# A change to a kernel

A Trainium2 kernel in raw Bass. Each change is traced through the code before it is run; then its result is given, and at the end why.

## The inputs

From the reference program:

~~~python
kernel_name = 'mk_xattn_ffn_d1_seqx_r8_e52e14'
~~~

The reference program's inputs, by name, type and shape:

~~~text
x: float32 [32, 56, 128]
ctx_1024: float32 [32, 1500, 128]
L0_xattn_Wq: float32 [128, 128]
L0_xattn_Wk: float32 [128, 128]
L0_xattn_Wv: float32 [128, 128]
L0_xattn_gru_wih: float32 [384, 128]
L0_xattn_gru_whh: float32 [384, 128]
L0_xattn_gru_bih: float32 [384]
L0_xattn_gru_bhh: float32 [384]
L0_xattn_slot_norm_w: float32 [128]
L0_xattn_input_norm_w: float32 [128]
L0_ffn_router_w: float32 [8, 128]
L0_ffn_w1: float32 [8, 512, 128]
L0_ffn_w2: float32 [8, 128, 512]
~~~

## The kernel

This version passes the check below. Parts that the changes do not touch are left out, as marked.

~~~python
from contextlib import ExitStack
import numpy as np
import concourse.bass as bass
from concourse import mybir
from concourse.alu_op_type import AluOpType as ALU
ACT = mybir.ActivationFunctionType
F32, F16 = mybir.dt.float32, mybir.dt.float16
AX_X = mybir.AxisListType.X
BATCH, SLOTS, D = 32, 56, 128
TOKENS = 1500
TP = 125
TPE = TP + 1
CHUNKS = TOKENS // TP
HALF = CHUNKS // 2
HI, LO = 0, 1
ITERS = 3
PAIR = 8
NPAIR = BATCH // PAIR
GROUP = 2
NG = PAIR // GROUP
GW = GROUP * SLOTS
PW = PAIR * SLOTS
ROWS = 2 * SLOTS
RT = PW // ROWS
STEPS = ITERS * PAIR
GSTEPS = ITERS * NG
RAW = 3
BANK = 512
TILE_TURNS = 2 * BANK // D
CTILES = 2 * CHUNKS // TILE_TURNS
EXPERTS, HIDDEN = 8, 512
HC = HIDDEN // D
CH = EXPERTS * HC
DOWN_LAG = CTILES
HRING = 4
PADW = PW + D - ROWS
WTILES = EXPERTS
SCALE = float(D) ** -0.5
CTX_UP, QK_UP, ATTN_UP, W_UP = 64.0, 64.0, 2.0 ** 15, 64.0
EPS_RMS, EPS_ATTN, EPS_LN = 1e-6, 1e-6, 1e-5
DMA = 16
XDMA_ROWS = 112
def slot_attention_moe(nc, x, ctx, wq, wk, wv, wih, whh, bih, bhh, slot_w, input_w, router, w1, w2, out):
    with ExitStack() as stack:
        def sb(name, shape, dt=F32):
            return stack.enter_context(nc.sbuf_tensor(name, shape, dt))
        def psum(name, shape):
            return stack.enter_context(nc.psum_tensor(name, shape, F32))
        def sem(name):
            return stack.enter_context(nc.semaphore(name))
        ctx_raw = sb("ctx_raw", [128, RAW, CHUNKS, D])
        ctx_rows = sb("ctx_rows", [128, PAIR, 2, CHUNKS, D], F16)
        ctx_cols = sb("ctx_cols", [128, PAIR, 2, CHUNKS, D], F16)
        ssq = sb("ssq", [128, 2, CHUNKS])
        ctx_ms = sb("ctx_ms", [128, 2, CHUNKS])
        ctx_rstd = sb("ctx_rstd", [128, 2, CHUNKS])
        soft = sb("soft", [128, 4, CHUNKS, SLOTS])
        attn = sb("attn", [128, 3, 2, CHUNKS, SLOTS], F16)
        top = sb("top", [128, 2, CHUNKS])
        rden = sb("rden", [128, 2, CHUNKS])
        h = sb("h", [128, NG, GW])
        q_rows = sb("q_rows", [GW, D])
        qk = sb("qk", [128, NG, 2, GW], F16)
        h_sq = sb("h_sq", [128, GW])
        h_ms = sb("h_ms", [GW, 1])
        h_rstd = sb("h_rstd", [GW, 1])
        first_ms = sb("first_ms", [GW, NG])
        first_rstd = sb("first_rstd", [GW, NG])
        z_gate = sb("z_gate", [128, 2, GW])
        zh = sb("zh", [128, 2, GW])
        inv_sum = sb("inv_sum", [128, GW])
        upd = sb("upd", [128, GW])
        gates = sb("gates", [128, 2 * GW])
        npre = sb("npre", [128, GW])
        x_in = sb("x_in", [ROWS, RT, D])
        acc = sb("acc", [ROWS, RT, D])
        normed = sb("normed", [ROWS, RT, D])
        stats = sb("stats", [ROWS, RT, 6])
        mv = sb("mv", [ROWS, RT, 2])
        row_var = sb("row_var", [ROWS, RT])
        row_rstd = sb("row_rstd", [ROWS, RT])
        ycols = sb("ycols", [128, PW])
        ycols16 = sb("ycols16", [128, 2, PW], F16)
        hidden = sb("hidden", [128, HRING, 2, PADW], F16)
        w1_t = sb("w1_t", [128, 2, EXPERTS, HIDDEN], F16)
        w2_t = sb("w2_t", [128, 2, EXPERTS, HIDDEN], F16)
        router_raw = sb("router_raw", [EXPERTS, D])
        router_t = sb("router_t", [128, EXPERTS])
        early = soft[:, :, :, :].rearrange("p r c k -> p (r c k)")
        stage = early[:, 0:2 * HC * D].rearrange("p (s c d) -> p s c d", s=2, c=HC)
        gru_raw = early[:, 2 * HC * D:2 * HC * D + 6 * D].rearrange("p (g d) -> p g d", d=D)
# ... lines 92 to 122 left out
        mix = sb("mix", [ROWS, RT, EXPERTS])
        score_ps = psum("score_ps", [128, 4, 512])
        upd_ps = psum("upd_ps", [128, 2, 512])
        gru_ps = psum("gru_ps", [128, 2, 512])
        Q_COLS, QT_COLS, SSQ_COL = slice(0, D), slice(D, D + GW), slice(D + GW, D + GW + 1)
# ... lines 128 to 139 left out
        scores_ready, max_ready, shift_ready = sem("scores_ready"), sem("max_ready"), sem("shift_ready")
        exp_ready, den_ready, rden_ready = sem("exp_ready"), sem("den_ready"), sem("rden_ready")
        den_scaled, inv_ready, r_ghn_ready = sem("den_scaled"), sem("inv_ready"), sem("r_ghn_ready")
        soft_ready, attn_hi_ready, attn_ready = sem("soft_ready"), sem("attn_hi_ready"), sem("attn_ready")
        upd_ready, upd_normed = sem("upd_ready"), sem("upd_normed")
# ... lines 145 to 163 left out
        LN_PER = 3
        LNT_PER = 2 * RT
        assert NG == RT and GW == ROWS
        def ln_tile(t):
            return RT + t + 1
        def tile_done_at(n):
            t, rest = divmod(n - LAG - GROUP - 1, GROUP)
            t -= GSTEPS - NG
            return t if 0 <= t < RT and rest == 0 else None
        def nth(i, per, n):
            return i * per + n
        def wait(eng, semaphore, value):
            eng.wait_ge(semaphore, value)
        def wait_reuse(eng, semaphore, i, per, n):
            if n >= 1:
                eng.wait_ge(semaphore, nth(i, per, n))
        class Chain:
            def __init__(self, eng, semaphore):
                self.eng, self.semaphore, self.base, self.count = eng, semaphore, 0, 0
            def enter(self, base):
                self.base, self.count = base, 0
            def link(self, ins):
                self.count += 1
                ins.then_inc(self.semaphore, 1)
                self.eng.wait_ge(self.semaphore, self.base + self.count)
        PRODUCTS = ((HI, HI), (HI, LO), (LO, HI))
        LAST = GSTEPS - 1
        FIRST_TILES = (RT - 1) * ROWS
        def gate_bank(gs):
            return score_ps[:, 0] if gs == LAST else gru_ps[:, 0]
        LAG = 3
        PREP = PAIR + 2
        EARLY = 2
        QUERIES_AT, TURN_Q_AT = 5 * HC + 1, 6 * HC + 3
        def early_at(n):
            b, rest = divmod(n - STEPS, GROUP)
            return b if 0 <= b < EARLY and rest == 0 else None
        ROUNDS = STEPS + LAG + 1
        def gates_at(n):
            gs, rest = divmod(n - LAG - 1, GROUP)
            return gs if 0 <= gs < GSTEPS and rest == 0 else None
        def slots_at(n):
            return gates_at(n - 1)
        def queries_at(n):
            m, rest = divmod(n + 2, GROUP)
            return m if rest == 0 and NG <= m < GSTEPS else None
        def up_home(n):
            return (score_ps if n % 4 < 2 else upd_ps)[:, n % 2, 0:PW]
        def cand_home(gs):
            return upd_ps[:, gs % 2, 2 * GW:3 * GW]
        def z_cand_home(gs):
            return upd_ps[:, gs % 2, 3 * GW:4 * GW]
        def squares(b):
            return ctx_cols[0:TP, b].rearrange("p h c d -> p (h c d)").bitcast(F32)\
                .rearrange("p (c d) -> p c d", c=CHUNKS)
        def cols_tile(b, t):
            flat = ctx_cols[:, b].rearrange("p h c d -> p (h c d)").bitcast(F32)
            return flat[:, t * BANK:(t + 1) * BANK]
        def raw_uses(b):
            return len(range(b % RAW, PAIR, RAW))
        def batch_of(i, b):
            return i * PAIR + b
        block = stack.enter_context(nc.Block())
        @block.sync
        def _(sp):
            def load_ctx(j, b):
                r = b % RAW
                src = ctx[batch_of(j, b):batch_of(j, b) + 1].rearrange("o (p c) d -> p (o c) d", c=CHUNKS)
                if b >= RAW:
                    wait(sp, rows_ready, nth(j, PAIR, b - RAW + 1))
                elif j > 0:
                    wait(sp, rows_ready, nth(j, PAIR, b + RAW * (raw_uses(b) - 1) + 1 - PAIR))
                sp.dma_start(ctx_raw[0:XDMA_ROWS, r], src[0:XDMA_ROWS]).then_inc(ctx_loaded[r], DMA)
                sp.dma_start(ctx_raw[XDMA_ROWS:TP, r], src[XDMA_ROWS:TP]).then_inc(ctx_loaded[r], DMA)
            def turn_ctx(j, b):
                wait(sp, rows_ready, nth(j, PAIR, b + 1))
                sp.dma_start(ctx_cols[:, b].rearrange("p h c d -> p (h c) d"),
                             ctx_rows[:, b].rearrange("p h c d -> p (h c d)"), transpose=True)\
                    .then_inc(cols_turned[b], DMA)
            def rows_of(t, j):
                return t[j * PAIR:(j + 1) * PAIR].rearrange("(t b) k d -> (b k) t d", b=2)
            load_ctx(0, 0)
            sp.dma_start(x_in[:], rows_of(x, 0)).then_inc(x_loaded, DMA)
# ... lines 247 to 262 left out
            def load_weights(t):
                if t >= 2:
                    sp.wait_ge(wtile_turned, t - 1)
                if t < WTILES:
                    src = w1[t].rearrange("(c p) d -> p c d", p=128)
                else:
                    src = w2[t - WTILES].rearrange("d (c p) -> d c p", p=128)
                sp.dma_start(stage[:, t % 2], src).then_inc(stage_loaded[t % 2], DMA)
# ... lines 271 to 277 left out
            def body(i, more):
                if more:
                    for b in range(RAW):
                        load_ctx(i + 1, b)
                    wait(sp, x1_ready, nth(i, RT, RT))
                    sp.dma_start(x_in[:], rows_of(x, i + 1)).then_inc(x_loaded, DMA)
                    for b in range(PAIR):
                        if b + RAW < PAIR:
                            load_ctx(i + 1, b + RAW)
                        turn_ctx(i + 1, b)
                wait(sp, mixed, nth(i, EXPERTS, EXPERTS))
                sp.dma_start(rows_of(out, i), acc[:]).then_inc(out_stored, DMA)
# ... lines 290 to 294 left out
        def _(pe):
# ... lines 296 to 308 left out
            def turn_normed(n):
                wait(pe, normed_ready, n)
                for t in range(RT):
                    mm = pe.transpose(gru_ps[:, 1, t * ROWS:(t + 1) * ROWS], normed[:, t, :],
                                      ident[0:ROWS, 0:ROWS])
                mm.then_inc(normed_turned, RT)
            def turn_slots(i, t):
                wait(pe, h_ready, nth(i, GSTEPS, GSTEPS - NG + t + 1))
                wait_reuse(pe, x1_ready, i, RT, t)
                pe.transpose(gru_ps[0:ROWS, 1, t * D:(t + 1) * D], h[:, t, :], ident[:, :]).then_inc(h_turned, 1)
            def turn_ffn_input(i, t):
                if t == 0:
                    wait(pe, shift_ready, nth(i, STEPS, STEPS))
                wait(pe, normed_ready, nth(i, LNT_PER, ln_tile(t)))
                home = score_ps[:, 2, 0:ROWS] if t == RT - 1 else score_ps[:, 3, t * ROWS:(t + 1) * ROWS]
                pe.transpose(home, normed[:, t, :], ident[0:ROWS, 0:ROWS]).then_inc(normed_turned, 1)
            def queries(i, m):
                g = m % NG
                wait(pe, h_squared, nth(i, GSTEPS, m + 1))
                wait_reuse(pe, qk_ready, i, GSTEPS, m)
                pe.matmul(gru_ps[0:GW, 1, SSQ_COL], h_sq[:, :], ones[:, 0:1], start=True, stop=True)
                pe.matmul(gru_ps[0:GW, 1, Q_COLS], h[:, g, :], wqk[:, :], start=True, stop=True).then_inc(q_mm, 1)
            def first_queries(i):
                wait(pe, h_squared, nth(i, GSTEPS, NG))
                for m in range(NG):
                    pe.matmul(gru_ps[0:GW, 0, m:m + 1], ycols[:, m * GW:(m + 1) * GW], ones[:, 0:1], start=True, stop=True)
                for m in range(NG):
                    mm = pe.matmul(gru_ps[0:GW, 1, m * D:(m + 1) * D], h[:, m, :], wqk[:, :], start=True, stop=True)
                mm.then_inc(q_mm, NG)
            def turn_first_q(i):
                wait(pe, q_ready, nth(i, GSTEPS, NG))
                for m in range(NG):
                    mm = pe.transpose(gru_ps[:, 0, m * GW:(m + 1) * GW], normed[:, m, :], ident[0:GW, 0:GW])
                mm.then_inc(q_turned, NG)
            def turn_q(i, m):
                wait(pe, q_ready, nth(i, GSTEPS, m + 1))
                pe.transpose(gru_ps[:, 1, QT_COLS], q_rows[:, :], ident[0:GW, 0:GW]).then_inc(q_turned, 1)
            def scores(i, s):
# ... lines 347 to 355 left out
                if s >= 3:
                    wait(pe, rden_ready, nth(i, STEPS, s - 2))
                else:
                    wait_reuse(pe, shift_ready, i, STEPS, s - 1)
                for c in range(CHUNKS):
                    o = (c % HALF) * SLOTS
                    for n, (cp, qp) in enumerate(PRODUCTS):
                        mm = pe.matmul(score_ps[:, 2 * (s % 2) + c // HALF, o:o + SLOTS], ctx_cols[:, b, cp, c, :],
                                       qk[:, g, qp, (b % GROUP) * SLOTS:(b % GROUP + 1) * SLOTS],
                                       start=(n == 0), stop=(n == 2))
                mm.then_inc(scores_ready, 1)
            def update_hi(i, s):
                b, gs = s % PAIR, s // GROUP
                wait(pe, attn_hi_ready, nth(i, STEPS, s + 1))
                if s % GROUP == 0:
                    wait_reuse(pe, h_ready, i, GSTEPS, gs - 1)
                o = (b % GROUP) * SLOTS
                for c in range(CHUNKS):
                    for cp in (HI, LO):
                        pe.matmul(upd_ps[:, gs % 2, o:o + SLOTS], ctx_rows[0:TPE, b, cp, c, :],
                                  attn[0:TPE, s % 3, HI, c, :], start=(s % GROUP == 0 and c == 0 and cp == HI),
                                  stop=False, skip_group_check=True)
                for c in range(CHUNKS):
                    pe.matmul(upd_ps[:, gs % 2, GW + o:GW + o + SLOTS], ones16[0:TPE, :], attn[0:TPE, s % 3, HI, c, :],
                              start=False, stop=False, skip_group_check=True)
            def update_lo(i, s):
                b, gs = s % PAIR, s // GROUP
                wait(pe, attn_ready, nth(i, STEPS, s + 1))
                o = (b % GROUP) * SLOTS
                for c in range(CHUNKS):
                    pe.matmul(upd_ps[:, gs % 2, o:o + SLOTS], ctx_rows[0:TPE, b, HI, c, :],
                              attn[0:TPE, s % 3, LO, c, :], start=False, stop=(c == CHUNKS - 1), skip_group_check=True)
                for c in range(CHUNKS):
                    mm = pe.matmul(upd_ps[:, gs % 2, GW + o:GW + o + SLOTS], ones16[0:TPE, :],
                                   attn[0:TPE, s % 3, LO, c, :], start=False, stop=(c == CHUNKS - 1),
                                   skip_group_check=True)
                mm.then_inc(upd_ready, 1)
            GATE_COLS = [slice(k * GW, (k + 1) * GW) for k in range(4)]
            def gates_of_slots(i, gs):
                if gs == LAST:
                    wait(pe, shift_ready, nth(i, STEPS, STEPS - 1))
                else:
                    wait_reuse(pe, npre_ready, i, GSTEPS, gs)
                for part in range(3):
                    cols = GATE_COLS[part if part < 2 else 3]
                    mm = pe.matmul(gate_bank(gs)[:, cols], wh_t[:, part * D:(part + 1) * D], h[:, gs % NG, :],
                                   start=(part == 0), stop=(part == 2), skip_group_check=True)
                mm.then_inc(last_ghn_mm if gs == LAST else ghn_mm, 1)
            def gates_of_updates(i, gs):
                wait(pe, upd_normed, nth(i, GSTEPS, gs + 1))
                if gs == LAST:
                    wait(pe, last_ghn_ready, nth(i, 1, 1))
                else:
                    wait(pe, ghn_ready, nth(i, LAST, gs + 1))
                for part in range(3):
                    mm = pe.matmul(gate_bank(gs)[:, GATE_COLS[part]], wx_t[:, part * D:(part + 1) * D], upd[:, :],
                                   start=False, stop=True, skip_group_check=True)
                mm.then_inc(gates_mm, 1)
            def up(i, n):
                e, c = divmod(n, HC)
                wait_reuse(pe, hid_ready, i, CH, n - 3)
                for k, (wp, yp) in enumerate(PRODUCTS):
                    mm = pe.matmul(up_home(n), w1_t[:, wp, e, c * D:(c + 1) * D], ycols16[:, yp, :],
                                   start=(k == 0), stop=(k == 2))
                mm.then_inc(up_ready, 1)
            def down(i, n):
                e, c = divmod(n, HC)
                wait(pe, hid_ready, nth(i, CH, n + 1))
                if c == 0:
                    wait_reuse(pe, mixed, i, EXPERTS, e - 1)
                for t in range(RT):
                    for k, (hp, wp) in enumerate(PRODUCTS):
                        mm = pe.matmul(score_ps[:, 2 + e % 2, t * D:(t + 1) * D],
                                       hidden[:, n % HRING, hp, t * ROWS:t * ROWS + D],
                                       w2_t[:, wp, e, c * D:(c + 1) * D], start=(c == 0 and t == 0 and k == 0),
                                       stop=(c == HC - 1 and k == 2), skip_group_check=True)
                mm.then_inc(down_ready, 1)
# ... lines 433 to 436 left out
            pe.wait_ge(wk_loaded, DMA)
            pe.matmul(score_ps[:, 0, 0:D], wq_sb[:, :], wk_sb[:, :], start=True, stop=True).then_inc(setup_mm, 1)
            turn_normed(RT)
            pe.wait_ge(gruw_loaded, 2 * DMA)
# ... lines 441 to 444 left out
            pe.wait_ge(router_loaded, DMA)
            pe.transpose(score_ps[:, 3, 0:EXPERTS], router_raw[:, :], ident[0:EXPERTS, 0:EXPERTS]).then_inc(setup_mm, 1)
            pe.wait_ge(wv_loaded, DMA)
            pe.wait_ge(setup_copied, 5)
            pe.matmul(score_ps[:, 0, 0:3 * D], wv_sb[:, :], wih_t[:, :], start=True, stop=True).then_inc(setup_mm, 1)
            pe.wait_ge(setup_copied, 6)
            pe.wait_ge(pads_filled, DMA)
# ... lines 452 to 471 left out
            def body(i, more):
                for n in range(STEPS - 1):
                    gs, m = gates_at(n), queries_at(n)
                    if gs is not None:
                        gates_of_slots(i, gs)
                    if m is not None:
                        queries(i, m)
                    if n >= LAG:
                        update_hi(i, n - LAG)
                        update_lo(i, n - LAG)
                    scores(i, n + 1)
                    if m is not None:
                        turn_q(i, m)
                    if tile_done_at(n) is not None:
                        turn_slots(i, tile_done_at(n))
                    if gs is not None:
                        gates_of_updates(i, gs)
                update_hi(i, STEPS - 4)
# ... lines 490 to 534 left out
        EXP_TANH = "exp_and_others"
        @block.scalar
        def _(act):
            def square_ctx(j, b):
                wait(act, ctx_loaded[b % RAW], nth(j, 2 * DMA * raw_uses(b), 2 * DMA * (b // RAW + 1)))
                nc.scalar.activation(squares(b), ctx_raw[0:TP, b % RAW], ACT.Square, scale=1.0 / CTX_UP)\
                    .then_inc(squared, 1)
            def rows_hi(j, b):
                wait(act, ctx_scaled, nth(j, PAIR, b + 1))
                nc.scalar.copy(ctx_rows[0:TP, b, HI], ctx_raw[0:TP, b % RAW]).then_inc(rows_hi_ready, 1)
            def copy_turned(j, b, t):
                wait(act, ctx_turned, nth(j, CTILES * PAIR, CTILES * b + t + 1))
                nc.scalar.copy(cols_tile(b, t), upd_ps[:, (CTILES * b + t) % 2, :]).then_inc(cols_by_act, 1)
            def copy_cols(dst, bank, n):
                wait(act, normed_turned, n)
                nc.scalar.copy(dst, bank[:, 0:PW]).then_inc(cols_ready, 1)
            def square_h(i, m):
                wait(act, h_ready, nth(i, GSTEPS, m - NG + 1))
                wait_reuse(act, q_mm, i, GSTEPS, m)
                nc.scalar.activation(h_sq[:, :], h[:, m % NG, :], ACT.Square).then_inc(h_squared, 1)
            def sum_of_squares(i, m):
                wait(act, q_mm, nth(i, GSTEPS, m + 1))
                nc.scalar.activation(h_ms[:, :], gru_ps[0:GW, 1, SSQ_COL], ACT.Identity, bias=h_eps[:, :], scale=1.0)\
                    .then_inc(h_ms_ready, 1)
            def scale_q(i, m):
                wait(act, h_rstd_ready, nth(i, GSTEPS, m + 1))
                nc.scalar.activation(q_rows[:, :], gru_ps[0:GW, 1, Q_COLS], ACT.Copy, scale=h_rstd[:, :])\
                    .then_inc(q_ready, 1)
            def qk_hi(i, m):
                wait(act, q_turned, nth(i, GSTEPS, m + 1))
                nc.scalar.activation(qk[:, m % NG, HI, :], gru_ps[:, 1, QT_COLS], ACT.Copy, scale=key_scale[:, :])\
                    .then_inc(qk_hi_ready, 1)
            def first_square_h(i):
                nc.scalar.activation(ycols[:, :], hflat, ACT.Square).then_inc(h_squared, NG)
            def first_sum_of_squares(i):
                wait(act, q_mm, nth(i, GSTEPS, NG))
                nc.scalar.activation(first_ms[:, :], gru_ps[0:GW, 0, 0:NG], ACT.Identity, bias=h_eps[:, :], scale=1.0)\
                    .then_inc(h_ms_ready, NG)
            def scale_first_q(i):
                wait(act, h_rstd_ready, nth(i, GSTEPS, NG))
                for m in range(NG):
                    ins = nc.scalar.activation(normed[:, m, :], gru_ps[0:GW, 1, m * D:(m + 1) * D], ACT.Copy,
                                               scale=first_rstd[:, m:m + 1])
                ins.then_inc(q_ready, NG)
            def first_qk_hi(i):
                wait(act, q_turned, nth(i, GSTEPS, NG))
                nc.scalar.activation(qk[:, :, HI, :], gru_ps[:, 0, 0:PW].rearrange("p (g w) -> p g w", g=NG), ACT.Copy,
                                     scale=key_scale[:, :]).then_inc(qk_hi_ready, NG)
            act.preload_act_table_set(EXP_TANH)
            hflat = h[:, :, :].rearrange("p g w -> p (g w)")
# ... lines 585 to 587 left out
            for k in range(1, PREP):
# ... lines 589 to 594 left out
                for t in (2 * k - 2, 2 * k - 1):
                    if t < 2 * WTILES:
                        act.wait_ge(wtile_turned, t + 1)
                        w = w1_t if t < WTILES else w2_t
                        nc.scalar.mul(w[:, HI, t % WTILES, :], score_ps[:, t % 4, :], W_UP).then_inc(wtile_hi, 1)
                if k - 1 < PAIR:
                    copy_turned(0, k - 1, 1)
# ... lines 602 to 610 left out
            def gate_tanh(i, gs):
                wait(act, gates_mm, nth(i, GSTEPS, gs + 1))
                wait_reuse(act, z_ready, i, GSTEPS, gs)
                for part in range(2):
                    nc.scalar.activation(gates[:, part * GW:(part + 1) * GW],
                                         gate_bank(gs)[:, part * GW:(part + 1) * GW], ACT.Tanh,
                                         bias=half_rz[:, part:part + 1], scale=0.5).then_inc(gates_tanh, 1)
            def gate_of_state(i, gs):
                wait(act, gates_tanh, nth(i, 2 * GSTEPS, 2 * gs + 2))
                wait_reuse(act, h_ready, i, GSTEPS, gs - 1)
                nc.scalar.activation(z_gate[:, gs % 2, :], gates[:, GW:2 * GW], ACT.Identity, bias=half_col[:, :],
                                     scale=0.5).then_inc(z_ready, 1)
            def candidate(i, gs):
                wait(act, npre_ready, nth(i, GSTEPS, gs + 1))
                nc.scalar.activation(cand_home(gs), npre[:, :], ACT.Tanh, bias=vec[:, 2:3]).then_inc(cand_ready, 1)
            def attn_hi(i, s):
                wait(act, soft_ready, nth(i, STEPS, s + 1))
                wait_reuse(act, upd_ready, i, STEPS, s - 2)
                nc.scalar.copy(attn[0:TP, s % 3, HI], soft[0:TP, s % 4]).then_inc(attn_hi_ready, 1)
            def halve_ghn(i, gs):
                if gs == LAST:
                    wait(act, last_ghn_mm, nth(i, 1, 1))
                else:
                    wait(act, ghn_mm, nth(i, LAST, gs + 1))
                nc.scalar.activation(gate_bank(gs)[:, 3 * GW:4 * GW], gate_bank(gs)[:, 3 * GW:4 * GW], ACT.Identity,
                                     bias=half_bhn[:, :], scale=0.5)\
                    .then_inc(last_ghn_ready if gs == LAST else ghn_ready, 1)
            def exponentials(i, n):
                wait(act, shift_ready, nth(i, STEPS, n + 1))
                nc.scalar.activation(soft[0:TP, n % 4], soft[0:TP, n % 4], ACT.Exp, scale=1.0 / QK_UP)\
                    .then_inc(exp_ready, 1)
            def body(i, more):
                for n in range(STEPS - 1):
                    gs, done, m = gates_at(n), slots_at(n), queries_at(n)
                    if m is not None:
                        square_h(i, m)
                        sum_of_squares(i, m)
                    if done is not None:
                        gate_tanh(i, done)
                        gate_of_state(i, done)
                    if n >= 2:
                        attn_hi(i, n - 2)
                    if m is not None:
                        scale_q(i, m)
                    if gs is not None:
                        halve_ghn(i, gs)
                    if done is not None:
                        candidate(i, done)
                    exponentials(i, n)
                    if m is not None:
                        qk_hi(i, m)
                gate_tanh(i, LAST - 2)
                gate_of_state(i, LAST - 2)
                attn_hi(i, STEPS - 3)
                exponentials(i, STEPS - 1)
                halve_ghn(i, LAST)
                candidate(i, LAST - 2)
                halve_ghn(i, LAST - 1)
                if more:
                    square_ctx(i + 1, 0)
                attn_hi(i, STEPS - 2)
                attn_hi(i, STEPS - 1)
                if more:
                    square_ctx(i + 1, 1)
                gate_tanh(i, LAST - 1)
                gate_of_state(i, LAST - 1)
                candidate(i, LAST - 1)
                gate_tanh(i, LAST)
                gate_of_state(i, LAST)
                candidate(i, LAST)
                for n, (cols, bank) in enumerate(((slice(0, FIRST_TILES), score_ps[:, 3, 0:FIRST_TILES]),
                                                  (slice(FIRST_TILES, PW), score_ps[:, 2, 0:ROWS]))):
                    wait(act, normed_turned, nth(i, LNT_PER, ln_tile(RT - 2 + n)))
                    nc.scalar.copy(ycols[:, cols], bank).then_inc(cols_ready, 1)
                    nc.scalar.copy(ycols16[:, HI, cols], bank).then_inc(y_hi_ready, 1)
                wait(act, router_shift, nth(i, 1, 1))
                nc.scalar.activation(rs_e[:], rs_z[:], ACT.Exp).then_inc(router_exp, 1)
                act.preload_act_table(ACT.Gelu)
                def hid_hi(n):
                    wait(act, gelu_ready, nth(i, CH, n + 1))
                    wait_reuse(act, down_ready, i, CH, n - HRING + 1)
                    nc.scalar.copy(hidden[:, n % HRING, HI, 0:PW], up_home(n)).then_inc(hid_hi_ready, 1)
                for n in range(CH):
                    wait(act, up_ready, nth(i, CH, n + 1))
                    nc.scalar.activation(up_home(n), up_home(n), ACT.Gelu, scale=1.0 / W_UP).then_inc(gelu_ready, 1)
                    if n >= 1:
                        hid_hi(n - 1)
# ... lines 698 to 722 left out
        def _(pool):
            chain = Chain(pool, pool_order)
            CTX_LINKS, LN_LINKS = 2, 1
            PRO = 4 + CTX_LINKS * PAIR + LN_LINKS
            PER = CTX_LINKS * PAIR + LN_LINKS + LN_LINKS * RT
            def root_ctx(j, b):
                r = b % 2
                wait(pool, ssq_ready, nth(j, PAIR, b + 1))
                chain.link(nc.gpsimd.tensor_tensor(ctx_ms[0:TP, r], ssq[0:TP, r], ssq_eps[0:TP, :], ALU.add))
                chain.link(nc.gpsimd.tensor_tensor(ctx_rstd[0:TP, r], ctx_ms[0:TP, r], mhalf[0:TP, :], ALU.pow))
            def multiply_ctx(b):
                rows = ctx_raw[0:TP, b % RAW]
                nc.gpsimd.tensor_tensor(rows, rows, ctx_rstd[0:TP, b % 2].unsqueeze(2).to_broadcast([TP, CHUNKS, D]),
                                        ALU.mult).then_inc(ctx_scaled, 1)
            def scale_ctx(j, b):
                root_ctx(j, b)
                multiply_ctx(b)
            def rstd_rows(n):
                wait(pool, var_ready, n)
                chain.link(nc.gpsimd.tensor_tensor(row_var[:, :], mv[:, :, 1], var_eps[:, :], ALU.add))
                nc.gpsimd.tensor_tensor(row_rstd[:, :], row_var[:, :], mhalf[0:ROWS, 0:RT], ALU.pow)\
                    .then_inc(rstd_ready, RT)
            def rstd_tile(i, t):
                wait(pool, var_ready, nth(i, LNT_PER, ln_tile(t)))
                chain.link(nc.gpsimd.tensor_tensor(row_var[:, t:t + 1], mv[:, t, 1:2], var_eps[:, 0:1], ALU.add))
                nc.gpsimd.tensor_tensor(row_rstd[:, t:t + 1], row_var[:, t:t + 1], mhalf[0:ROWS, 0:1], ALU.pow)\
                    .then_inc(rstd_ready, 1)
            def rstd_h(i, m):
                wait(pool, h_ms_ready, nth(i, GSTEPS, m + 1))
                nc.gpsimd.tensor_tensor(h_rstd[:, :], h_ms[:, :], mhalf[0:GW, 0:1], ALU.pow).then_inc(h_rstd_ready, 1)
            def first_rstd_h(i):
                wait(pool, h_ms_ready, nth(i, GSTEPS, NG))
                nc.gpsimd.tensor_tensor(first_rstd[:, :], first_ms[:, :], mhalf[0:GW, 0:NG], ALU.pow)\
                    .then_inc(h_rstd_ready, NG)
# ... lines 757 to 774 left out
            def keep_slots(i, gs):
                wait(pool, z_ready, nth(i, GSTEPS, gs + 1))
                nc.gpsimd.tensor_tensor(zh[:, gs % 2, :], z_gate[:, gs % 2, :], h[:, gs % NG, :], ALU.mult)\
                    .then_inc(zh_ready, 1)
            def attn_lo(i, s):
                wait(pool, attn_hi_ready, nth(i, STEPS, s + 1))
                nc.gpsimd.tensor_tensor(attn[0:TP, s % 3, LO], soft[0:TP, s % 4], attn[0:TP, s % 3, HI],
                                        ALU.subtract).then_inc(attn_ready, 1)
            def body(i, more):
                chain.enter(PRO + i * PER)
                for n in range(STEPS - 1):
                    if queries_at(n) is not None:
                        rstd_h(i, queries_at(n))
                    if slots_at(n) is not None:
                        keep_slots(i, slots_at(n))
                    if n >= 2:
                        attn_lo(i, n - 2)
                    if n >= 1:
                        s = n - 1
                        wait(pool, rden_ready, nth(i, STEPS, s + 1))
                        a = soft[0:TP, s % 4]
                        nc.gpsimd.tensor_tensor(a, a, rden[0:TP, s % 2].unsqueeze(2).to_broadcast([TP, CHUNKS, SLOTS]),
                                                ALU.mult).then_inc(soft_ready, 1)
                keep_slots(i, LAST - 2)
                attn_lo(i, STEPS - 3)
# ... lines 800 to 821 left out
        def _(dve):
            chain = Chain(dve, dve_order)
            LN_LINKS, ROUTER_LINKS = 1, 17
            PRO = 2 + LN_LINKS
            PER = LN_LINKS + LN_LINKS * RT + ROUTER_LINKS
            def sum_squares(j, b):
                wait(dve, squared, nth(j, PAIR, b + 1))
                wait_reuse(dve, ctx_scaled, j, PAIR, b - 1)
                nc.vector.tensor_reduce(ssq[0:TP, b % 2], squares(b), AX_X, ALU.add).then_inc(ssq_ready, 1)
            def rows_lo(j, b):
                wait(dve, rows_hi_ready, nth(j, PAIR, b + 1))
                nc.vector.tensor_tensor(ctx_rows[0:TP, b, LO], ctx_raw[0:TP, b % RAW], ctx_rows[0:TP, b, HI],
                                        ALU.subtract).then_inc(rows_ready, 1)
            def copy_turned(j, b):
                wait(dve, ctx_turned, nth(j, CTILES * PAIR, CTILES * b + 1))
                nc.vector.tensor_copy(cols_tile(b, 0), upd_ps[:, (CTILES * b) % 2, :]).then_inc(cols_by_dve, 1)
            def row_stats(src):
                for t in range(RT):
                    ins = nc.vector.bn_stats(stats[:, t, :], src[:, t, :])
                chain.link(ins)
                nc.vector.memset(spare[:, :], 0.0)
                for t in range(RT):
                    ins = nc.vector.bn_aggr(mv[:, t, :], stats[:, t, :])
                ins.then_inc(var_ready, RT)
            def normalize(src, n):
                wait(dve, rstd_ready, n)
                for t in range(RT):
                    ins = nc.vector.tensor_scalar(normed[:, t, :], src[:, t, :], mv[:, t, 0:1], row_rstd[:, t:t + 1],
                                                  ALU.subtract, ALU.mult)
                ins.then_inc(normed_ready, RT)
            def add_slots(i, t):
                wait(dve, h_turned, nth(i, RT, t + 1))
                if t == 0:
                    wait(dve, out_stored, nth(i, DMA, DMA))
                nc.vector.tensor_tensor(acc[:, t, :], gru_ps[0:ROWS, 1, t * D:(t + 1) * D], x_in[:, t, :], ALU.add)\
                    .then_inc(x1_ready, 1)
                wait(dve, x1_ready, nth(i, RT, t + 1))
                chain.link(nc.vector.bn_stats(stats[:, t, :], acc[:, t, :]))
                nc.vector.memset(spare[:, :], 0.0)
                nc.vector.bn_aggr(mv[:, t, :], stats[:, t, :]).then_inc(var_ready, 1)
            def norm_tile(i, t):
                wait(dve, rstd_ready, nth(i, LNT_PER, ln_tile(t)))
                nc.vector.tensor_scalar(normed[:, t, :], acc[:, t, :], mv[:, t, 0:1], row_rstd[:, t:t + 1],
                                        ALU.subtract, ALU.mult).then_inc(normed_ready, 1)
            def qk_lo(i, m):
                wait(dve, qk_hi_ready, nth(i, GSTEPS, m + 1))
                nc.vector.scalar_tensor_tensor(out=qk[:, m % NG, LO, :], in0=gru_ps[:, 1, QT_COLS],
                                               scalar=key_scale[:, :], in1=qk[:, m % NG, HI, :],
                                               op0=ALU.mult, op1=ALU.subtract).then_inc(qk_ready, 1)
            def first_qk_lo(i):
                wait(dve, qk_hi_ready, nth(i, GSTEPS, NG))
                nc.vector.scalar_tensor_tensor(out=qk[:, :, LO, :],
                                               in0=gru_ps[:, 0, 0:PW].rearrange("p (g w) -> p g w", g=NG),
                                               scalar=key_scale[:, :], in1=qk[:, :, HI, :],
                                               op0=ALU.mult, op1=ALU.subtract).then_inc(qk_ready, NG)
            dve.sem_inc(out_stored, DMA)
            tail = slice(TP - TP % 32, 128)
            nc.vector.memset(attn[tail, :, :, 1:CHUNKS, :], 0.0)
            eps_hi = float(np.float16(EPS_ATTN * ATTN_UP))
            nc.vector.memset(attn[tail, :, HI, 0, :], eps_hi)
            nc.vector.memset(attn[tail, :, LO, 0, :], EPS_ATTN * ATTN_UP - eps_hi)
            dve.wait_ge(setup_mm, 1)
            chain.link(nc.vector.tensor_copy(vec[:, :], gru_ps[:, 0, 0:8]))
            nc.vector.tensor_scalar(key_scale[:, :], vec[:, 7:8], SCALE * D * QK_UP / CTX_UP, None, ALU.mult)
            nc.vector.tensor_scalar(half_bhn[:, :], vec[:, 5:6], 0.5, None, ALU.mult)
            nc.vector.tensor_scalar(value_scale[:, :], vec[:, 7:8], D ** 0.5 / CTX_UP, None, ALU.mult)
            chain.link(nc.vector.tensor_tensor(half_rz[:, :], vec[:, 0:2], vec[:, 3:5], ALU.add))
            nc.vector.tensor_scalar(half_rz[:, :], half_rz[:, :], 0.5, None, ALU.mult).then_inc(setup_copied, 1)
            dve.wait_ge(setup_mm, 2)
            nc.vector.tensor_scalar(wqk[:, :], score_ps[:, 0, 0:D], vec[:, 6:7], None, ALU.mult).then_inc(setup_copied, 1)
            dve.wait_ge(x_loaded, DMA)
            row_stats(x_in)
            sum_squares(0, 0)
            normalize(x_in, RT)
            dve.wait_ge(setup_mm, 3)
            nc.vector.tensor_copy(wih_t[:, :], score_ps[:, 1, 0:3 * D]).then_inc(setup_copied, 1)
            dve.wait_ge(setup_mm, 4)
            nc.vector.tensor_copy(wh_t[:, :], score_ps[:, 2, 0:3 * D]).then_inc(setup_copied, 1)
            dve.wait_ge(setup_mm, 5)
            nc.vector.tensor_copy(router_t[:, :], score_ps[:, 3, 0:EXPERTS]).then_inc(setup_copied, 1)
            dve.wait_ge(setup_mm, 6)
            nc.vector.tensor_scalar(wx_t[:, :], score_ps[:, 0, 0:3 * D], value_scale[:, :], None, ALU.mult)\
                .then_inc(setup_copied, 1)
            sum_squares(0, 1)
            for k in range(1, PREP + 1):
                for t in (2 * k - 4, 2 * k - 3):
                    if 0 <= t < 2 * WTILES:
                        dve.wait_ge(wtile_hi, t + 1)
                        w = w1_t if t < WTILES else w2_t
                        nc.vector.scalar_tensor_tensor(out=w[:, LO, t % WTILES, :], in0=score_ps[:, t % 4, :], scalar=W_UP,
                                                       in1=w[:, HI, t % WTILES, :], op0=ALU.mult, op1=ALU.subtract)\
                            .then_inc(wtile_copied, 1)
                if k - 1 < PAIR:
# ... lines 915 to 921 left out
            def wide(a):
                return a.unsqueeze(2).to_broadcast([ROWS, RT, EXPERTS])
            def router_probs(i):
                logits = gru_ps[0:ROWS, 0, 0:RT * EXPERTS].rearrange("p (t e) -> p t e", e=EXPERTS)
                wait(dve, logits_ready, nth(i, 1, 1))
                chain.link(nc.vector.tensor_reduce(rs_m[:], logits, AX_X, ALU.max))
                nc.vector.tensor_tensor(rs_z[:], logits, wide(rs_m[:]), ALU.subtract).then_inc(router_shift, 1)
                wait(dve, router_exp, nth(i, 1, 1))
                chain.link(nc.vector.tensor_reduce(rs_m[:], rs_e[:], AX_X, ALU.add))
                chain.link(nc.vector.reciprocal(rs_m[:], rs_m[:]))
                chain.link(nc.vector.tensor_tensor(rs_p[:], rs_e[:], wide(rs_m[:]), ALU.mult))
            def largest(src, dst):
                chain.link(nc.vector.tensor_reduce(rs_m[:], src[:], AX_X, ALU.max))
                chain.link(nc.vector.tensor_tensor(rs_k[:], src[:], wide(rs_m[:]), ALU.is_equal))
                chain.link(nc.vector.tensor_tensor(rs_k[:], rs_k[:], rank[:], ALU.mult))
                chain.link(nc.vector.tensor_reduce(rs_m[:], rs_k[:], AX_X, ALU.max))
                chain.link(nc.vector.tensor_tensor(dst[:], rs_k[:], wide(rs_m[:]), ALU.is_equal))
            def second_largest():
                chain.link(nc.vector.scalar_tensor_tensor(out=rs_q[:], in0=rs_1[:], scalar=-2.0, in1=rs_p[:],
                                                          op0=ALU.mult, op1=ALU.add))
                largest(rs_q, rs_z)
            def mix_weights():
                chain.link(nc.vector.tensor_tensor(mix[:], rs_1[:], rs_z[:], ALU.add))
                chain.link(nc.vector.scalar_tensor_tensor(out=mix[:], in0=mix[:], scalar=1.0 / W_UP, in1=rs_p[:],
                                                          op0=ALU.mult, op1=ALU.mult))
            def banks(n):
                return score_ps[0:TP, 2 * (n % 2):2 * (n % 2) + 2, 0:HALF * SLOTS].rearrange("p h (c k) -> p h c k", k=SLOTS)
            def den_home(s, k):
                o = HALF * SLOTS + k * CHUNKS
                return score_ps[0:TP, 2 * ((s + 1) % 2) + 1, o:o + CHUNKS]
            def maxima(i, n):
                wait(dve, scores_ready, nth(i, STEPS, n + 1))
                nc.vector.tensor_reduce(top[0:TP, n % 2], banks(n), AX_X, ALU.max).then_inc(max_ready, 1)
            def subtract_maxima(i, n):
                wait(dve, max_ready, nth(i, STEPS, n + 1))
                wait_reuse(dve, attn_ready, i, STEPS, n - 3)
                tops = top[0:TP, n % 2].rearrange("p (h c) -> p h c", h=2).unsqueeze(3).to_broadcast([TP, 2, HALF, SLOTS])
                nc.vector.tensor_tensor(soft[0:TP, n % 4].rearrange("p (h c) k -> p h c k", h=2), banks(n), tops,
                                        ALU.subtract).then_inc(shift_ready, 1)
            def slot_sums(i, s):
                wait(dve, exp_ready, nth(i, STEPS, s + 1))
                nc.vector.tensor_reduce(den_home(s, 0), soft[0:TP, s % 4], AX_X, ALU.add).then_inc(den_ready, 1)
            def lower_sums(i, s):
                wait(dve, den_ready, nth(i, STEPS, s + 1))
                nc.vector.tensor_scalar(den_home(s, 1), den_home(s, 0), 1.0 / ATTN_UP, None, ALU.mult)\
                    .then_inc(den_scaled, 1)
            def invert_sums(i, s):
                wait(dve, den_scaled, nth(i, STEPS, s + 1))
                wait_reuse(dve, soft_ready, i, STEPS, s - 1)
                nc.vector.reciprocal(rden[0:TP, s % 2], den_home(s, 1)).then_inc(rden_ready, 1)
            def divide_by_sums(i, s):
                wait(dve, rden_ready, nth(i, STEPS, s + 1))
                a = soft[0:TP, s % 4]
                nc.vector.tensor_tensor(a, a, rden[0:TP, s % 2].unsqueeze(2).to_broadcast([TP, CHUNKS, SLOTS]),
                                        ALU.mult).then_inc(soft_ready, 1)
            def before_candidate(i, gs):
                if gs == LAST:
                    wait(dve, last_ghn_ready, nth(i, 1, 1))
                    wait(dve, cand_ready, nth(i, GSTEPS, gs))
                else:
                    wait(dve, ghn_ready, nth(i, LAST, gs + 1))
                wait(dve, gates_tanh, nth(i, 2 * GSTEPS, 2 * gs + 2))
                nc.vector.scalar_tensor_tensor(out=npre[:, :], in0=gates[:, 0:GW], scalar=1.0,
                                               in1=gate_bank(gs)[:, 3 * GW:4 * GW],
                                               op0=ALU.add, op1=ALU.mult).then_inc(r_ghn_ready, 1)
                wait(dve, r_ghn_ready, nth(i, GSTEPS, gs + 1))
                nc.vector.tensor_tensor(npre[:, :], gate_bank(gs)[:, 2 * GW:3 * GW], npre[:, :], ALU.add)\
                    .then_inc(npre_ready, 1)
            def scale_candidate(i, gs):
                wait(dve, cand_ready, nth(i, GSTEPS, gs + 1))
                nc.vector.scalar_tensor_tensor(out=z_cand_home(gs), in0=z_gate[:, gs % 2, :], scalar=1.0,
                                               in1=cand_home(gs), op0=ALU.subtract, op1=ALU.mult)\
                    .then_inc(cand_scaled, 1)
            def new_slots(i, gs):
                wait(dve, cand_scaled, nth(i, GSTEPS, gs + 1))
                wait(dve, zh_ready, nth(i, GSTEPS, gs + 1))
                nc.vector.tensor_tensor(h[:, gs % NG, :], zh[:, gs % 2, :], z_cand_home(gs), ALU.subtract)\
                    .then_inc(h_ready, 1)
            def divide_update(i, gs):
                wait(dve, upd_ready, nth(i, STEPS, GROUP * (gs + 1)))
                nc.vector.reciprocal(inv_sum[:, :], upd_ps[:, gs % 2, GW:2 * GW]).then_inc(inv_ready, 1)
                wait(dve, inv_ready, nth(i, GSTEPS, gs + 1))
                if gs == LAST:
                    wait(dve, gates_mm, nth(i, GSTEPS, gs))
                nc.vector.tensor_tensor(upd[:, :], upd_ps[:, gs % 2, 0:GW], inv_sum[:, :], ALU.mult)\
                    .then_inc(upd_normed, 1)
            def body(i, more):
                chain.enter(PRO + i * PER)
                for n in range(STEPS - 1):
                    gs, done, s = gates_at(n), slots_at(n), n - 1
                    maxima(i, n)
                    if queries_at(n - 1) is not None:
                        qk_lo(i, queries_at(n - 1))
                    if s >= 0:
                        slot_sums(i, s)
                    if done is not None:
                        before_candidate(i, done)
                    subtract_maxima(i, n)
                    if s >= 0:
                        lower_sums(i, s)
                    if done is not None:
                        scale_candidate(i, done)
                        new_slots(i, done)
                    if s >= 0:
                        invert_sums(i, s)
                    if gs is not None:
                        divide_update(i, gs)
                maxima(i, STEPS - 1)
                slot_sums(i, STEPS - 2)
                subtract_maxima(i, STEPS - 1)
                lower_sums(i, STEPS - 2)
                invert_sums(i, STEPS - 2)
                before_candidate(i, LAST - 2)
                slot_sums(i, STEPS - 1)
                divide_by_sums(i, STEPS - 2)
                lower_sums(i, STEPS - 1)
                invert_sums(i, STEPS - 1)
                divide_by_sums(i, STEPS - 1)
                scale_candidate(i, LAST - 2)
                new_slots(i, LAST - 2)
                divide_update(i, LAST - 1)
                add_slots(i, 0)
                if more:
                    sum_squares(i + 1, 0)
                divide_update(i, LAST)
                before_candidate(i, LAST - 1)
                add_slots(i, 1)
                before_candidate(i, LAST)
                scale_candidate(i, LAST - 1)
                new_slots(i, LAST - 1)
                norm_tile(i, 0)
                scale_candidate(i, LAST)
                new_slots(i, LAST)
                add_slots(i, 2)
                add_slots(i, 3)
                for t in range(1, RT):
                    norm_tile(i, t)
                for n, (cols, bank) in enumerate(((slice(0, FIRST_TILES), score_ps[:, 3, 0:FIRST_TILES]),
                                                  (slice(FIRST_TILES, PW), score_ps[:, 2, 0:ROWS]))):
                    wait(dve, y_hi_ready, nth(i, 2, n + 1))
                    wait(dve, cols_ready, nth(i, LN_PER, n + 2))
# ... lines 1063 to 1067 left out
                for n in range(CH + HC):
# ... lines 1069 to 1080 left out
                    if e >= 1 and c == 2:
# ... lines 1082 to 1084 left out
                        for t in range(RT):
                            ins = nc.vector.scalar_tensor_tensor(
                                out=acc[:, t, :], in0=score_ps[0:ROWS, 2 + (e - 1) % 2, t * D:(t + 1) * D],
                                scalar=mix[:, t, e - 1:e], in1=acc[:, t, :], op0=ALU.mult, op1=ALU.add)
                        ins.then_inc(mixed, 1)
                    if more:
# ... lines 1091 to 1105 left out
_INS = ['x', 'ctx_1024', 'L0_xattn_Wq', 'L0_xattn_Wk', 'L0_xattn_Wv', 'L0_xattn_gru_wih', 'L0_xattn_gru_whh',
        'L0_xattn_gru_bih', 'L0_xattn_gru_bhh', 'L0_xattn_slot_norm_w', 'L0_xattn_input_norm_w',
        'L0_ffn_router_w', 'L0_ffn_w1', 'L0_ffn_w2']
_OUT = ((32, 56, 128), 'float32')
def kernel(**inputs):
# ... lines 1111 to 1116 left out
    for name in _INS:
        a = _np.ascontiguousarray(inputs[name])
        arrays[f"in_{name}_dram"] = a
        args.append(nc.dram_tensor(f"in_{name}_dram", a.shape, _mybir.dt.from_np(a.dtype), kind="ExternalInput").ap())
    dt = _mybir.dt.from_np(_np.dtype(_OUT[1]))
    args.append(nc.dram_tensor("out_0_dram", _OUT[0], dt, kind="ExternalOutput").ap())
    slot_attention_moe(nc, *args)
    r = _run(nc, [arrays], core_ids=[0])
    return r.results[0]["out_0_dram"]
~~~

## The check

Each version is built for the chip and then run in the instruction-level simulator with its race detector on. The run must end, and the outputs must be finite and agree with the reference within bounds. A version can fail by a data race, a semaphore race, a deadlock, NaN or inf, wrong values, a read of memory that it has not written, or a refusal by the build. The simulator fills memory that was never written with NaN and refuses most reads of bytes that still belong to an earlier tile.

## Change 1, to the kernel above

~~~diff
--- before.py
+++ after.py
@@ -58,6 +58,8 @@
         attn = sb("attn", [128, 3, 2, CHUNKS, SLOTS], F16)
         top = sb("top", [128, 2, CHUNKS])
         rden = sb("rden", [128, 2, CHUNKS])
+        den = sb("den", [128, 2, CHUNKS])
+        low_den = sb("low_den", [128, 2, CHUNKS])
         h = sb("h", [128, NG, GW])
         q_rows = sb("q_rows", [GW, D])
         qk = sb("qk", [128, NG, 2, GW], F16)
@@ -635,6 +637,10 @@
                 nc.scalar.activation(gate_bank(gs)[:, 3 * GW:4 * GW], gate_bank(gs)[:, 3 * GW:4 * GW], ACT.Identity,
                                      bias=half_bhn[:, :], scale=0.5)\
                     .then_inc(last_ghn_ready if gs == LAST else ghn_ready, 1)
+            def lower_sums(i, s):
+                wait(act, den_ready, nth(i, STEPS, s + 1))
+                nc.scalar.activation(low_den[0:TP, s % 2], den[0:TP, s % 2], ACT.Copy, scale=1.0 / ATTN_UP)\
+                    .then_inc(den_scaled, 1)
             def exponentials(i, n):
                 wait(act, shift_ready, nth(i, STEPS, n + 1))
                 nc.scalar.activation(soft[0:TP, n % 4], soft[0:TP, n % 4], ACT.Exp, scale=1.0 / QK_UP)\
@@ -656,15 +662,19 @@
                         halve_ghn(i, gs)
                     if done is not None:
                         candidate(i, done)
+                    if n >= 1:
+                        lower_sums(i, n - 1)
                     exponentials(i, n)
                     if m is not None:
                         qk_hi(i, m)
                 gate_tanh(i, LAST - 2)
                 gate_of_state(i, LAST - 2)
                 attn_hi(i, STEPS - 3)
+                lower_sums(i, STEPS - 2)
                 exponentials(i, STEPS - 1)
                 halve_ghn(i, LAST)
                 candidate(i, LAST - 2)
+                lower_sums(i, STEPS - 1)
                 halve_ghn(i, LAST - 1)
                 if more:
                     square_ctx(i + 1, 0)
@@ -946,9 +956,6 @@
                                                           op0=ALU.mult, op1=ALU.mult))
             def banks(n):
                 return score_ps[0:TP, 2 * (n % 2):2 * (n % 2) + 2, 0:HALF * SLOTS].rearrange("p h (c k) -> p h c k", k=SLOTS)
-            def den_home(s, k):
-                o = HALF * SLOTS + k * CHUNKS
-                return score_ps[0:TP, 2 * ((s + 1) % 2) + 1, o:o + CHUNKS]
             def maxima(i, n):
                 wait(dve, scores_ready, nth(i, STEPS, n + 1))
                 nc.vector.tensor_reduce(top[0:TP, n % 2], banks(n), AX_X, ALU.max).then_inc(max_ready, 1)
@@ -960,15 +967,11 @@
                                         ALU.subtract).then_inc(shift_ready, 1)
             def slot_sums(i, s):
                 wait(dve, exp_ready, nth(i, STEPS, s + 1))
-                nc.vector.tensor_reduce(den_home(s, 0), soft[0:TP, s % 4], AX_X, ALU.add).then_inc(den_ready, 1)
-            def lower_sums(i, s):
-                wait(dve, den_ready, nth(i, STEPS, s + 1))
-                nc.vector.tensor_scalar(den_home(s, 1), den_home(s, 0), 1.0 / ATTN_UP, None, ALU.mult)\
-                    .then_inc(den_scaled, 1)
+                nc.vector.tensor_reduce(den[0:TP, s % 2], soft[0:TP, s % 4], AX_X, ALU.add).then_inc(den_ready, 1)
             def invert_sums(i, s):
                 wait(dve, den_scaled, nth(i, STEPS, s + 1))
                 wait_reuse(dve, soft_ready, i, STEPS, s - 1)
-                nc.vector.reciprocal(rden[0:TP, s % 2], den_home(s, 1)).then_inc(rden_ready, 1)
+                nc.vector.reciprocal(rden[0:TP, s % 2], low_den[0:TP, s % 2]).then_inc(rden_ready, 1)
             def divide_by_sums(i, s):
                 wait(dve, rden_ready, nth(i, STEPS, s + 1))
                 a = soft[0:TP, s % 4]
@@ -1017,8 +1020,6 @@
                     if done is not None:
                         before_candidate(i, done)
                     subtract_maxima(i, n)
-                    if s >= 0:
-                        lower_sums(i, s)
                     if done is not None:
                         scale_candidate(i, done)
                         new_slots(i, done)
@@ -1029,12 +1030,10 @@
                 maxima(i, STEPS - 1)
                 slot_sums(i, STEPS - 2)
                 subtract_maxima(i, STEPS - 1)
-                lower_sums(i, STEPS - 2)
                 invert_sums(i, STEPS - 2)
                 before_candidate(i, LAST - 2)
                 slot_sums(i, STEPS - 1)
                 divide_by_sums(i, STEPS - 2)
-                lower_sums(i, STEPS - 1)
                 invert_sums(i, STEPS - 1)
                 divide_by_sums(i, STEPS - 1)
                 scale_candidate(i, LAST - 2)
~~~

### Trace

1. The hunks in order.
 - `den`, `low_den`: two new SBUF tensors `[128, 2, CHUNKS]` F32, 96 bytes per partition each.
 - ScalarE gains `lower_sums`: waits `den_ready`, reads `den[s % 2]`, writes `low_den[s % 2]`, increments `den_scaled`.
 - ScalarE body: `lower_sums(i, n - 1)` before `exponentials(i, n)` for n >= 1. Tail: `lower_sums(STEPS - 2)` before `exponentials(STEPS - 1)`, and `lower_sums(STEPS - 1)` between `candidate(LAST - 2)` and `halve_ghn(LAST - 1)`.
 - VectorE: `den_home` (PSUM columns of `score_ps` banks 1 and 3) goes away. `slot_sums` writes `den`, `invert_sums` reads `low_den`.
 - VectorE: `lower_sums` and its three calls are removed, with their waits on `den_ready`.

2. Space and legality. Growth is 192 bytes per partition. The printed tensors come to about 197,000 bytes, but lines 92 to 122 are left out, so no exact total can be formed; the usable space is about 208 KiB. The new op is an ACT.Copy with an immediate scale of 2^-15, fp32 SBUF to SBUF, partitions 0 to 124. The Trainium skill's ScalarE page gives `func(scale * in + bias)`, with Copy available in every table set, so the set loaded for Exp serves it. Scaling by a power of two keeps the value the multiply gave.

3. Are the bytes written before they are read? For s=0 in body 0, at n=1, `slot_sums(0)` waits `exp_ready` >= 1, writes `den[:, 0]` and brings `den_ready` to 1. ScalarE waits for 1, writes `low_den[:, 0]` and brings `den_scaled` to 1. `invert_sums(0)` waits for 1 and reads `low_den[0:TP, 0]`. Partitions 0 to 124 match throughout. For s=1 the same happens with slot 1 and values 2. For s=23 the values are 24. Every first read follows its write.

4. Can `den` be overwritten too early? `slot_sums(s+2)` rewrites `den[s % 2]`. VectorE has already passed `wait(dve, den_scaled, nth(i, STEPS, s + 1))` in `invert_sums(s)`, and that count is raised by completion of the ScalarE read. For s=10 VectorE saw `den_scaled` >= 11 at n=11, while `slot_sums(12)` comes at n=13. In the tail, `invert_sums(22)` precedes `slot_sums(23)`, and 22 is the slot that body i+1 reuses first. `invert_sums(23)` covers slot 1. That hazard is ordered.

5. Can `low_den` be overwritten while the reciprocal reads it? ScalarE `lower_sums(s+2)` runs at n=s+3, after `attn_hi(s+1)` in the same trip. That call waits `soft_ready` >= s+2, raised by GPSIMD's multiply of step s+1, which waited `rden_ready` >= s+2. So the reciprocals of s and s+1 are both complete. For s=0, at n=3 `attn_hi(1)` needs `soft_ready` 2, hence `rden_ready` 2, before `lower_sums(2)` writes slot 0. In the tail, `lower_sums(22)` follows `attn_hi(21)`. `lower_sums(23)` reuses slot 1 from s=21, which that same `attn_hi(21)` covers with `rden_ready` 22. Across bodies, STEPS=24 keeps the parity, and `attn_hi(22)` and `attn_hi(23)` precede the next body's writes.

6. Does the loop deadlock, now that VectorE waits on ScalarE? ScalarE trip n reaches `lower_sums(n-1)` after `gate_tanh`, `attn_hi(n-2)`, `scale_q`, `halve_ghn` and `candidate(done)`. `candidate` needs `npre_ready` from `before_candidate(done)`, which VectorE issues before `invert_sums(n-1)`. `den_ready` = n comes from `slot_sums(n-1)`, earlier still, and it needs `exp_ready` n from the previous ScalarE trip. `scale_candidate` needs `cand_ready`, which ScalarE gives before `lower_sums`. `attn_hi(n-2)` needs `soft_ready` n-1, hence `rden_ready` n-1 from VectorE's previous trip. `halve_ghn` needs `gates_of_slots`, issued by PE at the head of its trip n. `exponentials(n)` needs `subtract_maxima(n)`, which lies before `invert_sums(n-1)` on VectorE. At n=22, `scores(23)` needs `rden_ready` 21, from `invert_sums(20)` in VectorE's trip 21. No cycle appears.

7. The tail is the tighter place. VectorE runs `maxima(23)`, `slot_sums(22)`, `subtract_maxima(23)`, `invert_sums(22)`. The last waits `den_scaled` 23 from ScalarE, which first needs `gate_tanh(9)` and `attn_hi(21)`. `gates_mm` 10 follows `divide_update(9)` at n=22, already issued; `soft_ready` 22 follows `invert_sums(21)`, also at n=22. Next, `before_candidate(9)` needs only `gates_tanh` and `ghn_ready`; `slot_sums(23)` needs `exponentials(23)`, which needs `shift_ready` 24, already given by `subtract_maxima(23)`.

8. `invert_sums(23)` now also sits behind ScalarE's `halve_ghn(LAST)` and `candidate(9)`. Could PE's `gates_of_slots(LAST)` need something from VectorE at or past `invert_sums(23)`? PE's tail is partly left out. Its printed wait is `shift_ready` 23, from `subtract_maxima(22)`. Before the change, `attn_hi(22)` and `candidate(9)` already followed `halve_ghn(LAST)` on ScalarE, so PE could not have needed update 22 or `h_ready` 10 first in a version that passes. The other VectorE signals in that stretch, `rden_ready` 24 and `soft_ready` 23 and 24, have no printed PE consumer at that point; the `rden_ready` wait in `scores` stops at 21. `candidate(9)` needs `npre_ready` 10, issued on VectorE before `slot_sums(23)`. The tail advances.

9. Do the removed PSUM accesses take an ordering with them? `scores(s)` waits `rden_ready` >= s-2, raised by `invert_sums(s-3)` in VectorE trip s-2, after `subtract_maxima(s-2)`, which last reads the banks being overwritten. For s=10, the signal comes from `invert_sums(7)` in trip 8, after `subtract_maxima(8)`. No VectorE wait stands on `shift_ready` itself; the order rests on VectorE's queue, which the Trainium skill calls strict FIFO. The RAW warning about small tails concerns a dependent operand, and the reciprocal reads nothing of the subtraction. The removed `lower_sums` waited only on `den_ready` from an earlier instruction. Banks 1 and 3 simply lose two accesses.

10. Are the semaphores still single-sourced? `den_ready` is raised only by VectorE and waited for by ScalarE; `den_scaled` is raised only by ScalarE and waited for by VectorE. Each gets 24 increments per body, matching `nth(i, STEPS, ...)`. The `soft` in-place multiply still waits `rden_ready`, which follows `slot_sums` through `den_ready` and `den_scaled`. No ambiguous count arises.

11. Weighing: the riskiest new access is ScalarE rewriting `low_den[s % 2]` under the reciprocal, and `wait(act, soft_ready, nth(i, STEPS, s + 1))` in the preceding `attn_hi` closes it. The remaining uncertainty is the unprinted PE tail and the FIFO order in step 9. The forecast is that the version passes.

Verdict before the run: it passes the check (chance of passing: 90 in 100).

### Result

The version passed the check.

## Why change 1 passed

A near version failed with a data race:

~~~text
PsumBankConflict: PSUM bank conflict (core 0): Activation READ(score_ps) and the earlier DVE READ(score_ps) both use PSUM bank 3, partitions 0-31, and nothing orders them: the earlier instruction is DVE instruction #73 and engine Activation is only synchronized with DVE instructions through #72.
Prior Instruction I-16552 : DVE TensorTensor wait:S[max_ready]>=2 out=[dt.float32@soft_set+672:[[2688, 125], [1, 672]]] in=[dt.float32@score_ps_set+1024:[[2048, 125], [512, 2], [1, 336]], dt.float32@top_set+12:[[24, 125], [1, 12], [0, 56]]] op=AluOpType.subtract  update:S[shift_ready]++1
[cut]
~~~

From that version to this one:

~~~diff
--- before.py
+++ after.py
@@ -59,4 +59,6 @@
         top = sb("top", [128, 2, CHUNKS])
         rden = sb("rden", [128, 2, CHUNKS])
+        den = sb("den", [128, 2, CHUNKS])
+        low_den = sb("low_den", [128, 2, CHUNKS])
         h = sb("h", [128, NG, GW])
         q_rows = sb("q_rows", [GW, D])
@@ -214,7 +216,4 @@
         def z_cand_home(gs):
             return upd_ps[:, gs % 2, 3 * GW:4 * GW]
-        def den_home(s, k):
-            o = HALF * SLOTS + k * CHUNKS
-            return score_ps[0:TP, 2 * ((s + 1) % 2) + 1, o:o + CHUNKS]
         def squares(b):
             return ctx_cols[0:TP, b].rearrange("p h c d -> p (h c d)").bitcast(F32)\
@@ -641,5 +640,5 @@
             def lower_sums(i, s):
                 wait(act, den_ready, nth(i, STEPS, s + 1))
-                nc.scalar.activation(den_home(s, 1), den_home(s, 0), ACT.Copy, scale=1.0 / ATTN_UP)\
+                nc.scalar.activation(low_den[0:TP, s % 2], den[0:TP, s % 2], ACT.Copy, scale=1.0 / ATTN_UP)\
                     .then_inc(den_scaled, 1)
             def exponentials(i, n):
@@ -969,9 +968,9 @@
             def slot_sums(i, s):
                 wait(dve, exp_ready, nth(i, STEPS, s + 1))
-                nc.vector.tensor_reduce(den_home(s, 0), soft[0:TP, s % 4], AX_X, ALU.add).then_inc(den_ready, 1)
+                nc.vector.tensor_reduce(den[0:TP, s % 2], soft[0:TP, s % 4], AX_X, ALU.add).then_inc(den_ready, 1)
             def invert_sums(i, s):
                 wait(dve, den_scaled, nth(i, STEPS, s + 1))
                 wait_reuse(dve, soft_ready, i, STEPS, s - 1)
-                nc.vector.reciprocal(rden[0:TP, s % 2], den_home(s, 1)).then_inc(rden_ready, 1)
+                nc.vector.reciprocal(rden[0:TP, s % 2], low_den[0:TP, s % 2]).then_inc(rden_ready, 1)
             def divide_by_sums(i, s):
                 wait(dve, rden_ready, nth(i, STEPS, s + 1))
~~~

The easiest place to break was the move of `lower_sums` to ScalarE. It waits only `den_ready`, which `slot_sums(i, s)` raises, and VectorE issues `subtract_maxima(i, s + 1)` soon after that, at once for s = 0 and behind `before_candidate` in some later trips.

In the near version the sums still lived in `den_home`, bank `2 * ((s + 1) % 2) + 1`. For s = 0 that is bank 3, and `subtract_maxima` for n = 1 reads banks 2 and 3. The message names that subtraction (`S[max_ready]>=2`, `soft_set+672`) as DVE #73, with Activation synchronized only through #72, likely `slot_sums(0)`. The ScalarE reader is not printed, but is likely `lower_sums(0)`. ScalarE's `shift_ready` wait stands in `exponentials(i, n)`, after it.

The deciding rule is in the message and in the Trainium skill's PSUM page: two engines may not use one bank and quadrant together unordered, two reads included, even at disjoint columns.

In this version `low_den[0:TP, s % 2], den[0:TP, s % 2]` puts both operands in SBUF, so ScalarE no longer touches that bank there. The kernel before the change kept `den_home` safely because all its users were on VectorE.

Slot reuse is ordered by `den_scaled` for `den`, and for `low_den` by the `soft_ready` wait in `attn_hi`. The new version was not run on a chip.

The trace in hindsight. Steps 2, 4 and 5 decided it: the new op is "SBUF to SBUF", and both two-slot buffers are ordered against reuse.

Step 9 is false at "Banks 1 and 3 simply lose two accesses": each step loses four, the reduce's write, the multiply's read and write, and the reciprocal's read, from three instructions. Step 2's "about 197,000 bytes" recounts to 195,400 for the printed tensors, 195,592 with the two new ones.

Step 8 rested in part on PE's left-out tail; the PE signals that step 7 needs come from the printed loop. The pass settles, for the simulator, that the tail does not deadlock and that the build finds space. It does not settle the chip.

To carry over. When an instruction moves to another engine, check every PSUM bank it reads or writes against the first engine's other reads and writes of that bank, before it as well as after it: the queue order that protected them is gone, and a wait on the producer covers only what precedes the producer.
